# A change to a kernel

A Trainium2 kernel in raw Bass. Each change is traced through the code before it is run; then its result is given, and at the end why.

## The inputs

From the reference program:

~~~python
kernel_name = 'mk_conv_preact_d4_conv_nchw16_r4_534e66'
~~~

The reference program's inputs, by name, type and shape:

~~~text
x: float32 [8, 16, 32, 32]
L0_conv_W: float32 [4, 4, 48, 48, 3, 3]
L0_conv_b: float32 [4, 4, 48]
L1_conv_K: float32 [3, 3, 16, 16]
L3_conv_W: float32 [4, 4, 48, 48, 3, 3]
L3_conv_b: float32 [4, 4, 48]
~~~

## The kernel

This version passes the check below. Parts that the changes do not touch are left out, as marked.

~~~python
from contextlib import ExitStack
import numpy as np
import concourse.bass as bass
from concourse import mybir
F32 = mybir.dt.float32
F16 = mybir.dt.float16
ALU = mybir.AluOpType
ACT = mybir.ActivationFunctionType
AX = mybir.AxisListType
COLS, ROWS = 4, 4
N_GRID = COLS * ROWS
C = 16
RIGHT, UP, DOWN = range(3)
IMAGES, SIDE = 8, 32
HALVES = 2
NI = IMAGES // HALVES
PAIRS = SIDE // 2
PITCH = SIDE + 2
STORED = PAIRS + 1
PIX = PAIRS * SIDE
Q = 2 * C
TAPS = 6
NINE = 9
W_SCALE = 256.0
# ... lines 25 to 31 stand in the diff
    (3, 0): ("dve", ("act", "act", "dve", "dve")),
    (3, 1): ("dve", ("act", "act", "dve", "dve")),
    (3, 2): ("dve", ("act", "act", "dve", "dve")),
# ... lines 35 to 46 stand in the diff
ORDER = sorted(((c, r) for c in range(COLS) for r in range(ROWS)), key=lambda cr: (2 * cr[0] + cr[1], cr[0]))
def streams_in(c, r):
    if c == 0:
        return [DOWN]
    return [RIGHT] + [UP] * (r < ROWS - 1) + [DOWN] * (r > 0)
# ... lines 52 to 63 left out
IN_PLACE, TWO_PACKED, THREE, THREE_PACKED = range(4)
# ... lines 65 to 68 left out
    ins = streams_in(c, r)
# ... lines 70 to 82 left out
WEIGHTS = {
    IN_PLACE: (4 * Q, NINE, [(slice(0, 4 * Q), slice(0, NINE), slice(NINE, 2 * NINE))]),
    TWO_PACKED: (4 * Q, 3, [(slice(0, 4 * Q), slice(0, 3), slice(3, 6))]),
    THREE: (3 * Q, TAPS, [(slice(0, 3 * Q), slice(0, TAPS), slice(TAPS, 2 * TAPS))]),
    THREE_PACKED: (4 * Q, 2 * TAPS + 2, [(slice(3 * Q, 4 * Q), slice(0, 2 * TAPS), slice(0, 2 * TAPS)),
                                         (slice(0, 3 * Q), slice(2 * TAPS, 2 * TAPS + 2), slice(2 * TAPS, 2 * TAPS + 2))]),
# ... lines 89 to 95 stand in the diff
SETS = [("L0", c, r) for c, r in ORDER] + [("L1",) + CONV] + [("L3", c, r) for c, r in ORDER]
def set_shape(s):
    if s[0] == "L1":
        return 1, 1
    return len(streams_in(*s[1:])), len(streams_out(*s[1:]))
def width_of(s):
    return 4 * Q if scheme_of(s) == IN_PLACE else set_shape(s)[1] * Q
def scheme_of(s):
    return IN_PLACE if s[0] == "L1" else scheme(*s[1:])
def jobs_in(c, r):
    if c <= 0:
        return [(0, 4, 1, k) for k in range(NI if c == 0 else 1)]
    return [(first, count, tiles, k) for first, count, tiles in PARTS[len(streams_out(c, r))] for k in range(NI // tiles)]
def images_in(c, r, k):
    if c == 0:
        return [k]
    _, _, tiles, n = jobs_in(c, r)[k]
    return [t * (NI // tiles) + n for t in range(tiles)]
def lanes_of(c, r, stream):
# ... lines 115 to 118 left out
    for first, count, tiles in PARTS[len(outs)]:
        each = NI // tiles
        if first <= outs.index(stream) < first + count:
            return [(t * each, each, 128 // tiles * t + Q * (outs.index(stream) - first), slot) for t in range(tiles)]
        slot += each
def item_of(r, stream):
# ... lines 125 to 146 stand in the diff
            return ctx.enter_context(nc.sbuf_tensor(name, shape, dt))
        def sem(name):
            return ctx.enter_context(nc.semaphore(name))
        res = sb("res", [128, HALVES, PIX], F32)
        inp = [[sb(f"inp{b}{r}", [128, NI, 2, STORED, PITCH], F16) for r in range(ROWS)] for b in range(HALVES)]
        cell_rows = [[sb(f"cell_out{b}{k}", [128, 1 + NI * 2 * STORED, PITCH], F16) for k in range(2)] for b in range(HALVES)]
        cell_out = [[t[:, 1:].rearrange("p (i e a) x -> p i e a x", i=NI, e=2) for t in ts] for ts in cell_rows]
        normed_rows = [sb(f"normed16_{b}", [128, 1 + 2 * STORED, PITCH], F16) for b in range(HALVES)]
# ... lines 155 to 163 stand in the diff
        const = sb("const", [128, 257], F32)
        averager, partner, row_mask = const[:, 0:128], const[:, 128:256], const[:, 256:257]
        stat6 = sb("stat6", [128, HALVES, 6], F32)
        own = sb("own", [128, HALVES, 2], F32)
        mean, offset, share, var4, root, inverse, better, scale = (
# ... lines 169 to 179 stand in the diff
        zeroed = sem("zeroed")
# ... lines 181 to 195 stand in the diff
        shifts_moved = [sem(f"shifts_moved{b}") for b in range(HALVES)]
        packed_early = sem("packed_early")
        packed = sem("packed")
        dve_shift_done = sem("dve_shift_done")
        act_shift_done = sem("act_shift_done")
        dve_moved = sem("dve_moved")
        act_moved = sem("act_moved")
        pool_moved = {(b, r): sem(f"pool_moved{b}_{r}") for b in range(HALVES) for r in range(ROWS)}
        moved = {(b, r, s): sem(f"moved{b}_{r}_{s}") for b in range(HALVES) for r in range(ROWS) for s in range(3)}
# ... lines 205 to 220 stand in the diff
        def moves(st, queue="sp"):
            _, i, b = st
            _, c, r = SETS[i]
# ... lines 224 to 260 left out
        cell_no = {st: n for b in range(HALVES) for n, st in enumerate(halves[b])}
        cells = [st for st in program if st[0] == "cell"]
        packing = [st for st in cells if scheme(*SETS[st[1]][1:]) in (TWO_PACKED, THREE_PACKED)]
        packed_at = {}
        for st in packing:
# ... lines 266 to 285 left out
        for n, st in enumerate(late):
# ... lines 287 to 294 left out
        arrivals, left, copied_from = {}, {}, {}
        for st in cells:
            _, i, b = st
            _, c, r = SETS[i]
            if (c, r) != (0, 0):
                for s in streams_in(c, r) if c else []:
# ... lines 301 to 307 left out
                    else:
                        signal = arrival(b, r, s)
                        arrivals[st, s].append((signal, totals[signal.name]))
            for s in streams_out(c, r):
                tc, tr = target(c, r, s)
                signal = arrival(b, tr, s) if tc < COLS else None
# ... lines 314 to 320 left out
        for st in cells:
            if SETS[st[1]][1:] not in HIGH_ON_ACT + [(COLS - 1, ROWS - 1)]:
                for j in jobs[st]:
# ... lines 324 to 352 stand in the diff
                        sp.wait_ge(cell_written, emptied[jobs[st][k]][1])
                    bank_no = k
# ... lines 355 to 363 stand in the diff
        @block.gpsimd
        def _(pool):
            pool.memset(zeros[:, :], 0.0).then_inc(zeros_ready, 1)
            for b in range(HALVES):
                last = pool.memset(normed_rows[b][:, :, :], 0.0)
            last.then_inc(zeroed, 1)
            for b in range(HALVES):
                for r in range(ROWS):
                    pool.memset(inp[b][r][:, :, 0, 0:STORED:PAIRS, :], 0.0)
                    last = pool.memset(inp[b][r][:, :, 1, 0:STORED:PAIRS, :], 0.0)
                    if (b, r) in shifts:
                        last = pool.memset(shifts[b, r][:, :, 0:STORED:PAIRS, :], 0.0)
            last.then_inc(zeroed, 1)
# ... lines 377 to 401 left out
        def _(pe):
            def conv(st, k):
                _, i, b = st
                n_out = set_shape(SETS[i])[1]
                first, count, tiles, _ = jobs_in(*SETS[i][1:])[k]
                m = count * Q
                r = SETS[i][2]
                steps = products(scheme_of(SETS[i]))
                j = jobs[st][k]
                for n, (rows, plane, off, dx, block_no) in enumerate(steps):
                    if k == 0 and n == 0 and scheme_of(SETS[i]) == TWO_PACKED:
                        pe.wait_ge(packed, pack_no[st] - 1)
                    if k == 0 and st in pack_no and plane == 1 and steps[n - 1][1] != 1:
                        pe.wait_ge(packed, pack_no[st])
                    for t, image in enumerate(images_in(*SETS[i][1:], k)):
# ... lines 417 to 434 stand in the diff
                            if t == 0 and n == 0:
                                pe.wait_ge(high_split, entries.index((i, b)) + 1)
                            if t == 0 and plane == 1 and steps[n - 1][1] == 0:
                                pe.wait_ge(low_split, entries.index((i, b)) + 1)
                            source = normed_rows[b]
                        else:
                            rows = 1 + (2 * t + plane) * STORED
                            if n == 0:
                                pe.wait_ge(high_done, high_no[jobs[above][t]])
                            if plane == 1 and steps[n - 1][1] == 0:
                                pe.wait_ge(cell_written, emptied[jobs[above][t]][1])
# ... lines 446 to 452 stand in the diff
                            last.then_inc(sums_ready, 1)
# ... lines 454 to 506 stand in the diff
                if st in copied_before:
                    eng.wait_ge(cell_written, emptied[jobs[st][k]][1])
                    for (to, source), _ in copies(st, name):
                        last = copy(to, source)
                    last.then_inc(shift_done, 1)
            def even_rows(st, k):
                if st in copied_before:
                    eng.wait_ge(shift_done, copied_before[st] + 1)
                    for _, (to, source) in copies(st, name):
                        last = copy(to, source)
                    last.then_inc(done, 1)
            return shift, even_rows
        @block.scalar
        def _(act):
            shift, even_rows = copier(act, act.copy, "act")
# ... lines 522 to 575 stand in the diff
            def step(ins):
                done[0] += 1
                ins.then_inc(dve_step, 1)
                dve.wait_ge(dve_step, done[0])
# ... lines 580 to 644 stand in the diff
            def conv_add(st):
                b, j = st[2], jobs[st][0]
                y = bank[j % BANKS][:, :].rearrange("p (a x) -> p a x", a=PAIRS)
                r = res[:, b, :].rearrange("p (a x) -> p a x", a=PAIRS)
                dve.wait_ge(sums_ready, j + 1)
# ... lines 650 to 682 stand in the diff
                    r = SETS[i][2]
                    to = inp[b][r]
                    ins = streams_in(*SETS[i][1:])
                    waits = ins[1:2] if which == "early" else ins[-1:] if len(ins) == 3 else ins
                    for s in waits:
                        for signal, count in arrivals[st, s]:
                            dve.wait_ge(signal, count)
                    if which == "early":
                        dve.tensor_copy(to[3 * Q:4 * Q, :, 0], to[Q:2 * Q, :, 0]).then_inc(packed_early, 1)
                    elif len(ins) == 3:
                        dve.tensor_copy(to[3 * Q:4 * Q, :, 1], to[2 * Q:3 * Q, :, 0]).then_inc(packed, 1)
                    else:
                        for plane in range(2):
                            dve.tensor_copy(to[2 * Q:4 * Q, :, plane, 0:PAIRS],
                                            to[0:2 * Q, :, plane, 1:STORED]).then_inc(packed, 1)
            def cell(st):
                _, i, b = st
                last_cell = SETS[i][1:] == (COLS - 1, ROWS - 1)
                n = cell_no[st]
                if n >= 2:
                    for signal, count in left.get(halves[b][n - 2], []):
                        dve.wait_ge(signal, count)
                if n < 2:
                    dve.wait_ge(zeroed, 3)
                for k, j in enumerate(jobs[st]):
                    pack(st, k)
                    m = emptied[j][1] - 1
                    t = act_out[:, m % T_RING, :]
                    dve.wait_ge(act_bank_read, m + 1)
                    if last_cell:
                        dve.tensor_tensor(res[:, b, :], res[:, b, :], t, ALU.add).then_inc(cell_written, 1)
                        dve.wait_ge(cell_written, m + 1)
                    else:
                        t = t.rearrange("p (a x) -> p a x", a=PAIRS)
                        high = cell_out[b][n % 2][:, k, 0, 0:PAIRS, 1:1 + SIDE]
                        low = cell_out[b][n % 2][:, k, 1, 0:PAIRS, 1:1 + SIDE]
                        if SETS[i][1:] not in HIGH_ON_ACT:
                            dve.tensor_copy(high, t).then_inc(high_done, 1)
                            highs[0] += 1
                        if k:
                            shift(st, k - 1)
                        if SETS[i][1:] not in HIGH_ON_ACT:
                            dve.wait_ge(high_done, highs[0])
                        dve.tensor_tensor(low, t, high, ALU.subtract).then_inc(cell_written, 1)
                    if k:
                        even_rows(st, k - 1)
                shift(st, k)
                pack(st, len(jobs[st]))
                even_rows(st, k)
# ... lines 732 to 752 stand in the diff
    return np.ascontiguousarray(v.reshape(HALVES, 128, PIX))
def from_lanes(v):
    v = v.reshape(HALVES, NI, 2, C, PAIRS, SIDE).transpose(0, 1, 3, 4, 2, 5)
    return np.ascontiguousarray(v.reshape(IMAGES, C, SIDE, SIDE))
def in_place_set(w, outs):
    v = np.zeros((NI, 2, C, 3, 3, NI, 2, C), w.dtype)
    for t in range(NI):
        for n, o in enumerate(outs):
            part = w[o * C:o * C + C]
# ... lines 762 to 772 left out
        part = w[o * C:o * C + C].reshape(C, n_in, C, 3, 3)
        for off in range(2):
# ... lines 775 to 796 left out
    weights = np.zeros((len(SETS), 128, RAW_WIDTH), np.float32)
    biases = np.zeros((128, 8 * N_GRID), np.float32)
# ... lines 799 to 834 left out
~~~

## The check

Each version is built for the chip and then run in the instruction-level simulator with its race detector on. The run must end, and the outputs must be finite and agree with the reference within bounds. A version can fail by a data race, a semaphore race, a deadlock, NaN or inf, wrong values, a read of memory that it has not written, or a refusal by the build. The simulator fills memory that was never written with NaN and refuses most reads of bytes that still belong to an earlier tile. The race detector takes semaphore waits and drains, with what follows from them, as order. Queue order serves between TensorE's matmuls and transposes, except in the row-tile case below; on another engine it does not order a compute instruction's write after an earlier compute instruction's read, whatever the distance. It also counts as data races, when nothing orders them, two engines on one PSUM bank and 32-partition quadrant, reads included; two matmuls from different row tiles of one tiling mode into one bank and quadrant; and two Pool instructions in which different Q7 cores both read or both write the same 16 partitions, the cores being counted from each operand's start partition. A wait on an engine's compute instruction covers its earlier compute instructions. Most reads of SBUF or PSUM bytes last written under another tensor's name are refused, padding included.

## Change 1, to the kernel above

~~~diff
--- before.py
+++ after.py
@@ -25,7 +25,6 @@
 GN_EPS = 1e-05
 BANKS = 8
 T_RING = 4
-W_RING = 6
 RAW_RING = 3
 COPIED_COLS = (COLS - 1,)
 COPIED_BY = {
@@ -35,12 +34,13 @@
 }
 HIGH_ON_ACT = [(1, 1), (1, 2), (2, 1), (2, 2), (3, 0), (3, 2)]
 NOT_PACKED = [(3, 1), (3, 2)]
-WEIGHTS_AHEAD = 2
+AFTER = {(0, 0): [2], (0, 1): [3], (1, 0): [4], (1, 1): [5], (2, 1): [6], (3, 1): [7], (4, 1): [8], (5, 1): [16],
+         (6, 0): [9], (6, 1): [17], (7, 1): [10], (8, 1): [11], (9, 0): [18], (9, 1): [12], (10, 0): [13], (10, 1): [14],
+         (11, 1): [15],
+         (17, 0): [19], (17, 1): [20], (18, 0): [21], (18, 1): [22], (19, 1): [23], (20, 1): [24], (21, 1): [25],
+         (23, 0): [26], (23, 1): [27], (24, 1): [28], (26, 0): [29], (26, 1): [30], (27, 0): [31], (28, 1): [32]}
 BUSY_N = 256
-NORM_BUSY = (0, 8, 2)
-GATES_BUSY = 4
-CONV_BUSY = (14, 12)
-ENTRY_BUSY = (20, 0)
+ENTRY_BUSY = {0: 12}
 CELL_BUSY = {
     (1, 0, 0): 4, (1, 1, 0): 20, (3, 3, 1): 10,
 }
@@ -89,7 +89,8 @@
 }
 BLOCKS = 2 * TAPS + 2
 RAW_WIDTH = BLOCKS * 3 * Q
-W_WIDTH = 2 * NINE * 4 * Q
+SIZES = {"first": 2 * NINE * 4 * Q, "heavy": BLOCKS * 3 * Q, "light": 4 * TAPS * Q // 2}
+SLOTS = {"first": 4, "heavy": 3, "light": 4}
 PARTS = {1: [(0, 1, 4)], 2: [(0, 2, 2)], 3: [(0, 2, 2), (2, 1, 4)]}
 PACK_AHEAD = 2
 CONV = (-1, -1)
@@ -125,22 +126,19 @@
     return items(r).index(stream)
 def items(r):
     return sorted(streams_out(0, r), reverse=True)
-BOTH = None
-def halves_of(st):
-    return range(HALVES) if st[2] is BOTH else [st[2]]
+def size_of(s):
+    return {IN_PLACE: "first", THREE_PACKED: "heavy"}.get(scheme_of(s), "light")
 def program_order():
     def grid(first):
         return [("cell", i, b) for i in range(first, first + N_GRID) for b in range(HALVES)]
-    def entry(n):
-        return [("norm", n, BOTH), ("enter", n, 0), ("enter", n, 1)]
-    first, second = grid(0), grid(N_GRID + 1)
-    return ([("stats", 0, 0), ("stats", 0, 1)] + entry(0) + first[:-1] + [("stats", 1, 0), first[-1], ("stats", 1, 1)] +
-            entry(1) + [("conv", N_GRID, 0), ("stats", 2, 0), ("conv", N_GRID, 1), ("stats", 2, 1)] +
-            [("norm", 2, BOTH), ("gates", 2, BOTH)] + entry(3) + second)
+    entry = [("mean", 0, 0), ("var", 0, 0), ("mean", 0, 1), ("var", 0, 1)]
+    middle = [("mean", 1, 0), ("var", 1, 0), ("mean", 1, 1), ("var", 1, 1), ("conv", N_GRID, 0),
+              ("mean", 2, 0), ("var", 2, 0), ("gates", 2, 0), ("conv", N_GRID, 1),
+              ("mean", 3, 0), ("var", 3, 0), ("mean", 2, 1), ("var", 2, 1), ("gates", 2, 1),
+              ("mean", 3, 1), ("var", 3, 1)]
+    return entry + grid(0) + middle + grid(N_GRID + 1)
 def jobs_of(st):
-    if st[0] == "cell":
-        return len(jobs_in(*SETS[st[1]][1:]))
-    return {"norm": 2, "gates": 1, "conv": 1, "stats": 0, "enter": 0}[st[0]]
+    return len(jobs_in(*SETS[st[1]][1:])) if st[0] == "cell" else 1
 def build(nc, x, weights, biases, consts, out):
     with ExitStack() as ctx:
         def sb(name, shape, dt):
@@ -155,9 +153,10 @@
         normed16 = [t[:, 1:].rearrange("p (e a) x -> p e a x", e=2) for t in normed_rows]
         normed = sb("normed", [128, HALVES, PIX], F32)
         zeros = sb("zeros", [128, BUSY_N], F16)
+        warm = sb("warm", [128, 1], F32)
         act_out = sb("act_out", [128, T_RING, PIX], F32)
         raw = sb("raw", [128, RAW_RING, RAW_WIDTH], F32)
-        w16 = sb("w16", [128, W_RING, W_WIDTH], F16)
+        w16 = {size: [sb(f"w16_{size}{n}", [128, SIZES[size]], F16) for n in range(SLOTS[size])] for size in SIZES}
         shifts = {(b, r): sb(f"shifts{b}{r}", [3 * Q, NI, STORED, PITCH], F16)
                   for b in range(HALVES) for r in range(1, ROWS - 1)}
         bias = sb("bias", [128, 8 * COLS * ROWS], F32)
@@ -169,11 +168,14 @@
             sb(name, [128, HALVES], F32) for name in
             ("mean", "offset", "share", "var4", "root", "inverse", "better", "scale"))
         rowsum = sb("rowsum", [128, HALVES, SIDE], F32)
+        tokens = sb("tokens", [128, HALVES, SIDE], F32)
+        mean16 = sb("mean16", [128, HALVES], F32)
         prod = sb("prod", [128, HALVES, PIX], F32)
         gate = sb("gate", [128, HALVES, PAIRS], F32)
         bank = [ctx.enter_context(nc.psum_tensor(f"bank{i}", [128, PIX], F32)) for i in range(BANKS)]
         x_loaded = [sem(f"x_loaded{b}") for b in range(HALVES)]
         consts_loaded = sem("consts_loaded")
+        biases_loaded = sem("biases_loaded")
         raw_loaded = [sem(f"raw_loaded{i}") for i in range(RAW_RING)]
         raw_high = sem("raw_high")
         weights_ready = sem("weights_ready")
@@ -181,15 +183,15 @@
         zeros_ready = sem("zeros_ready")
         sums_ready = sem("sums_ready")
         act_bank_read = sem("act_bank_read")
-        dve_bank_read = sem("dve_bank_read")
+        dve_bank_read = [sem(f"dve_bank_read{b}") for b in range(HALVES)]
         high_done = sem("high_done")
         cell_written = sem("cell_written")
         dve_step = sem("dve_step")
-        stat_ready = sem("stat_ready")
-        var_ready = sem("var_ready")
-        root_ready = sem("root_ready")
-        rowsum_ready = sem("rowsum_ready")
-        gated = sem("gated")
+        stat_ready = [sem(f"stat_ready{b}") for b in range(HALVES)]
+        var_ready = [sem(f"var_ready{b}") for b in range(HALVES)]
+        root_ready = [sem(f"root_ready{b}") for b in range(HALVES)]
+        rowsum_ready = [sem(f"rowsum_ready{b}") for b in range(HALVES)]
+        stats_done = [sem(f"stats_done{b}") for b in range(HALVES)]
         high_split = sem("high_split")
         low_split = sem("low_split")
         stored = sem("stored")
@@ -205,16 +207,14 @@
         program = program_order()
         order = [(st, k) for st in program for k in range(jobs_of(st))]
         jobs = {st: [j for j, (o, _) in enumerate(order) if o == st] for st in program}
-        emptied, counts = {}, {act_bank_read: 0, dve_bank_read: 0}
+        emptied, counts = {}, {signal.name: 0 for signal in (act_bank_read, *dve_bank_read)}
         for st in program:
-            signal = act_bank_read if st[0] == "cell" else dve_bank_read
+            signal = act_bank_read if st[0] == "cell" else dve_bank_read[st[2]]
             for j in jobs[st]:
-                counts[signal] += 1
-                emptied[j] = (signal, counts[signal])
-        norms = [st for st in program if st[0] == "norm"]
-        gatings = [st for st in program if st[0] == "gates"]
+                counts[signal.name] += 1
+                emptied[j] = (signal, counts[signal.name])
         feeds = {0: 0, 1: N_GRID, 3: N_GRID + 1}
-        entries = [(feeds[n], b) for kind, n, b in program if kind == "enter"]
+        entries = [(feeds[n], b) for n in feeds for b in range(HALVES)]
         halves = {b: [st for st in program if st[0] == "cell" and st[2] == b] for b in range(HALVES)}
         def arrival(b, r, s):
             return pool_moved[b, r] if s == RIGHT else moved[b, r, s]
@@ -324,29 +324,36 @@
                     high_no[j] = len(high_no) + 1
         def written(st):
             return emptied[jobs[st][-1]][1]
-        def split_at(st):
-            kind, i, b = st
-            if kind == "conv" or kind == "cell" and b == HALVES - 1:
-                return [i + WEIGHTS_AHEAD] if b == HALVES - 1 and i + WEIGHTS_AHEAD < len(SETS) else []
-            return []
+        splits = [0, 1] + [i for at in AFTER for i in AFTER[at]]
+        split_no = {i: n + 1 for n, i in enumerate(splits)}
+        home, user, slot_of = {}, {}, {}
+        for i in splits:
+            size = size_of(SETS[i])
+            n = len([o for o in home if size_of(SETS[o]) == size])
+            home[i] = w16[size][n % SLOTS[size]]
+            user[i] = slot_of.get((size, n % SLOTS[size]))
+            slot_of[size, n % SLOTS[size]] = i
         block = ctx.enter_context(nc.Block())
         @block.sync
         def _(sp):
-            def load_weights(i):
+            def load_weights(p):
+                i = splits[p]
                 rows, blocks, _ = WEIGHTS[scheme_of(SETS[i])]
                 width = blocks * width_of(SETS[i])
-                if i >= RAW_RING:
-                    sp.wait_ge(weights_ready, i - RAW_RING + 1)
-                sp.dma_start(raw[0:rows, i % RAW_RING, 0:width], weights[i, 0:rows, 0:width]).then_inc(
-                    raw_loaded[i % RAW_RING], 16)
-            for b in range(HALVES):
-                sp.dma_start(res[:, b, :], x[b]).then_inc(x_loaded[b], 16)
+                if p >= RAW_RING:
+                    sp.wait_ge(weights_ready, p - RAW_RING + 1)
+                sp.dma_start(raw[0:rows, p % RAW_RING, 0:width], weights[i, 0:rows, 0:width]).then_inc(
+                    raw_loaded[p % RAW_RING], 16)
+            sp.dma_start(res[:, 0, :], x[0]).then_inc(x_loaded[0], 16)
             sp.dma_start(const[:, :], consts).then_inc(consts_loaded, 16)
-            sp.dma_start(bias[:, :], biases).then_inc(consts_loaded, 16)
-            for i in range(RAW_RING):
-                load_weights(i)
+            sp.dma_start(res[:, 1, :], x[1]).then_inc(x_loaded[1], 16)
+            sp.dma_start(bias[:, :], biases).then_inc(biases_loaded, 16)
             ahead = RAW_RING
-            for st in cells:
+            for at, st in enumerate(cells):
+                while at and ahead < len(splits) and split_no[splits[ahead - RAW_RING]] <= 2 + len(
+                        [i for o in cells[:at] for i in AFTER.get(o[1:], [])]):
+                    load_weights(ahead)
+                    ahead += 1
                 bank_no = -1
                 for k, signal, source, to in moves(st):
                     if k > bank_no:
@@ -355,9 +362,6 @@
                     sp.dma_start(to, source).then_inc(signal, 16)
                 if bank_no < len(jobs[st]) - 1:
                     sp.wait_ge(cell_written, written(st))
-                while st[2] == 0 and ahead < len(SETS) and ahead <= st[1] + RAW_RING:
-                    load_weights(ahead)
-                    ahead += 1
             for b in range(HALVES):
                 sp.dma_start(out[b], res[:, b, :]).then_inc(stored, 16)
             sp.wait_ge(stored, 16 * HALVES)
@@ -417,18 +421,30 @@
                         p, w = 128 // tiles * t, (block_no * n_out + first) * Q
                         source = shifts[b, r][0:rows, image] if plane == 2 else inp[b][r][0:rows, image, plane]
                         last = pe.matmul(bank[j % BANKS][p:p + m, :],
-                                         w16[0:rows, i % W_RING, w:w + m],
+                                         home[i][0:rows, w:w + m],
                                          source[:, off:off + PAIRS, dx:dx + SIDE],
                                          start=n == 0, stop=n == len(steps) - 1)
                 last.then_inc(sums_ready, 1)
-            def conv_in_place(st):
+            emitted = {}
+            def conv_in_place(st, end=3 * NINE):
                 _, i, b = st
                 r = SETS[i][2]
                 entered = (i, b) in entries
                 above = None if entered else next(o for o in halves[b] if SETS[o[1]] == (SETS[i][0], 0, r - 1))
                 steps = products(IN_PLACE)
                 tiles = [slice(0, 128)] if SETS[i] == ("L1",) + CONV else [slice(Q * t, Q * t + Q) for t in range(NI)]
-                for n, (_, plane, off, dx, block_no) in enumerate(steps):
+                begin = emitted.get(st, 0)
+                emitted[st] = end
+                if begin == 0:
+                    for j in jobs[st]:
+                        if j >= BANKS:
+                            pe.wait_ge(*emptied[j - BANKS])
+                    if st[0] == "cell" and entered:
+                        keep_busy(jobs[st][0], ENTRY_BUSY.get(i, 0) if b == 0 else 0)
+                    pe.wait_ge(raw_high, split_no[i])
+                for n, (_, plane, off, dx, block_no) in list(enumerate(steps))[begin:end]:
+                    if n == NINE:
+                        pe.wait_ge(weights_ready, split_no[i])
                     for t, lanes in enumerate(tiles):
                         if entered:
                             rows = 1 + plane * STORED
@@ -446,7 +462,7 @@
                             source = cell_rows[b][cell_no[above] % 2]
                         first = rows + off - 1
                         last = pe.matmul(bank[jobs[st][t] % BANKS][:, :],
-                                         w16[lanes, i % W_RING, block_no * 4 * Q:block_no * 4 * Q + 4 * Q],
+                                         home[i][lanes, block_no * 4 * Q:block_no * 4 * Q + 4 * Q],
                                          source[lanes, first:first + PAIRS, dx:dx + SIDE],
                                          start=n == 0, stop=n == len(steps) - 1)
                         if n == len(steps) - 1:
@@ -454,53 +470,78 @@
             def keep_busy(j, n):
                 for _ in range(n):
                     pe.matmul(bank[j % BANKS][:, 0:BUSY_N], zeros[:, 0:128], zeros[:, :], start=True, stop=True)
-            pe.wait_ge(zeros_ready, 1)
-            for j, (st, k) in enumerate(order):
-                kind, i, b = st
-                in_place = kind in ("cell", "conv") and scheme_of(SETS[i]) == IN_PLACE
-                if in_place and k:
-                    continue
-                for n in range(j, j + len(jobs[st]) if in_place else j + 1):
-                    if n >= BANKS:
-                        pe.wait_ge(*emptied[n - BANKS])
-                if kind == "norm":
-                    keep_busy(j, NORM_BUSY[0 if i == 0 else 1 if k == 0 else 2])
-                elif kind == "gates":
-                    keep_busy(j, GATES_BUSY)
-                elif kind == "conv":
-                    keep_busy(j, CONV_BUSY[b])
-                elif k == 0 and (i, b) in entries:
-                    keep_busy(j, ENTRY_BUSY[b])
-                elif k == 0:
-                    keep_busy(j, CELL_BUSY.get((SETS[i][1], SETS[i][2], b), 0))
-                if j == 0:
-                    pe.wait_ge(consts_loaded, 32)
-                if kind == "norm":
-                    pe.wait_ge(stat_ready, 2 * norms.index(st) + k + 1)
-                    h = halves_of(st)
-                    pe.matmul(bank[j % BANKS][:, 0:len(h)], averager, (share if k else own[:, :, 0])[:, h[0]:h[-1] + 1],
-                              start=True, stop=True).then_inc(sums_ready, 1)
-                elif kind == "gates":
-                    pe.wait_ge(rowsum_ready, gatings.index(st) + 1)
-                    h = halves_of(st)
-                    pe.matmul(bank[j % BANKS][:, 0:len(h) * SIDE], partner, rowsum[:, h[0]:h[-1] + 1, :].rearrange("p b x -> p (b x)"),
-                              start=True, stop=True).then_inc(sums_ready, 1)
-                else:
+            def statistic(st, data):
+                _, n, b = st
+                j = jobs[st][0]
+                if j >= BANKS:
+                    pe.wait_ge(*emptied[j - BANKS])
+                pe.wait_ge(stat_ready[b], 2 * n + (1 if st[0] == "mean" else 2))
+                pe.matmul(bank[j % BANKS][:, 0:1], averager, data, start=True, stop=True).then_inc(sums_ready, 1)
+            def group_mean(n, b):
+                statistic(("mean", n, b), own[:, b, 0:1])
+            def group_var(n, b):
+                statistic(("var", n, b), share[:, b:b + 1])
+            def partner_sums(st):
+                j, b = jobs[st][0], st[2]
+                pe.wait_ge(*emptied[j - BANKS])
+                pe.wait_ge(rowsum_ready[b], 1)
+                pe.matmul(bank[j % BANKS][:, 0:SIDE], partner, tokens[:, b, :], start=True, stop=True).then_inc(sums_ready, 1)
+            def grid_cell(st):
+                _, i, b = st
+                if scheme_of(SETS[i]) == IN_PLACE:
+                    conv_in_place(st)
+                    return
+                for k, j in enumerate(jobs[st]):
+                    pe.wait_ge(*emptied[j - BANKS])
                     if k == 0:
+                        keep_busy(j, CELL_BUSY.get((SETS[i][1], SETS[i][2], b), 0))
                         pe.wait_ge(zeroed, 2)
-                        pe.wait_ge(weights_ready, i + 1)
-                    if in_place:
-                        conv_in_place(st)
-                        continue
-                    for s in streams_in(*SETS[i][1:]) if k == 0 else []:
-                        for signal, count in arrivals[st, s]:
-                            pe.wait_ge(signal, count)
-                    if k == 0:
+                        pe.wait_ge(weights_ready, split_no[i])
+                        for s in streams_in(*SETS[i][1:]):
+                            for signal, count in arrivals[st, s]:
+                                pe.wait_ge(signal, count)
                         if st in early_no:
                             pe.wait_ge(packed_early, early_no[st])
                         if st in shift_no:
                             pe.wait_ge(shifts_moved[b], shift_no[st])
                     conv(st, k)
+            pe.wait_ge(zeros_ready, 1)
+            pe.wait_ge(consts_loaded, 16)
+            group_mean(0, 0)
+            group_var(0, 0)
+            group_mean(0, 1)
+            group_var(0, 1)
+            for st in cells[:2 * N_GRID]:
+                grid_cell(st)
+            convs = [("conv", N_GRID, b) for b in range(HALVES)]
+            root_cell = ("cell", N_GRID + 1, 0)
+            group_mean(1, 0)
+            group_var(1, 0)
+            group_mean(1, 1)
+            conv_in_place(convs[0], 5)
+            group_var(1, 1)
+            conv_in_place(convs[0])
+            conv_in_place(convs[1], 8)
+            group_mean(2, 0)
+            conv_in_place(convs[1], 13)
+            group_var(2, 0)
+            conv_in_place(convs[1], 24)
+            partner_sums(("gates", 2, 0))
+            conv_in_place(convs[1])
+            group_mean(3, 0)
+            group_var(3, 0)
+            group_mean(2, 1)
+            conv_in_place(root_cell, 1)
+            group_var(2, 1)
+            conv_in_place(root_cell, 8)
+            partner_sums(("gates", 2, 1))
+            conv_in_place(root_cell, 18)
+            group_mean(3, 1)
+            conv_in_place(root_cell, 23)
+            group_var(3, 1)
+            conv_in_place(root_cell)
+            for st in cells[2 * N_GRID + 1:]:
+                grid_cell(st)
         def copier(eng, copy, name):
             shift_done, done = copiers[name]
             def shift(st, k):
@@ -522,54 +563,62 @@
             def weights_high(i):
                 rows, blocks, _ = WEIGHTS[scheme_of(SETS[i])]
                 width = blocks * width_of(SETS[i])
-                act.wait_ge(raw_loaded[i % RAW_RING], 16 * (i // RAW_RING + 1))
-                if i >= W_RING:
-                    kind = "conv" if SETS[i - W_RING][0] == "L1" else "cell"
-                    act.wait_ge(sums_ready, jobs[kind, i - W_RING, HALVES - 1][-1] + 1)
-                act.activation(w16[0:rows, i % W_RING, 0:width], raw[0:rows, i % RAW_RING, 0:width], ACT.Copy,
+                p = split_no[i] - 1
+                act.wait_ge(raw_loaded[p % RAW_RING], 16 * (p // RAW_RING + 1))
+                if user[i] is not None:
+                    kind = "conv" if SETS[user[i]][0] == "L1" else "cell"
+                    act.wait_ge(sums_ready, jobs[kind, user[i], HALVES - 1][-1] + 1)
+                act.activation(home[i][0:rows, 0:width], raw[0:rows, p % RAW_RING, 0:width], ACT.Copy,
                                scale=W_SCALE).then_inc(raw_high, 1)
-            act.wait_ge(consts_loaded, 32)
-            for i in range(WEIGHTS_AHEAD):
-                weights_high(i)
-            n = 0
-            for st in program:
-                kind, i, b = st
-                if kind == "norm":
-                    act.wait_ge(var_ready, norms.index(st) + 1)
-                    h = slice(halves_of(st)[0], halves_of(st)[-1] + 1)
-                    act.activation(root[:, h], var4[:, h], ACT.Sqrt).then_inc(root_ready, 1)
-                elif kind == "cell":
-                    _, c, r = SETS[i]
-                    col = 4 * ((0 if i < N_GRID else N_GRID) + c * ROWS + r)
-                    part = [k if c == 0 else int(first > 0) for k, (first, _, _, _) in enumerate(jobs_in(c, r))]
-                    high_too = (c, r) in HIGH_ON_ACT and (c, r) != (COLS - 1, ROWS - 1)
+            def square_root(n, b):
+                act.wait_ge(var_ready[b], n + 1)
+                act.activation(root[:, b:b + 1], var4[:, b:b + 1], ACT.Sqrt).then_inc(root_ready[b], 1)
+            def evacuate(st):
+                _, i, b = st
+                _, c, r = SETS[i]
+                col = 4 * ((0 if i < N_GRID else N_GRID) + c * ROWS + r)
+                part = [k if c == 0 else int(first > 0) for k, (first, _, _, _) in enumerate(jobs_in(c, r))]
+                high_too = (c, r) in HIGH_ON_ACT
+                if high_too:
+                    for signal, count in left.get(halves[b][cell_no[st] - 2], []):
+                        act.wait_ge(signal, count)
+                for k, j in enumerate(jobs[st]):
+                    act.wait_ge(sums_ready, j + 1)
                     if high_too:
-                        if cell_no[st] < 2:
-                            act.wait_ge(zeroed, 3)
-                        else:
-                            for signal, count in left.get(halves[b][cell_no[st] - 2], []):
-                                act.wait_ge(signal, count)
-                    for k, j in enumerate(jobs[st]):
-                        act.wait_ge(sums_ready, j + 1)
-                        if high_too:
-                            act.activation(cell_out[b][cell_no[st] % 2][:, k, 0, 0:PAIRS, 1:1 + SIDE],
-                                           bank[j % BANKS][:, :].rearrange("p (a x) -> p a x", a=PAIRS), ACT.Relu,
-                                           bias=bias[:, col + part[k]:col + part[k] + 1], scale=1.0 / W_SCALE)
-                        if n >= T_RING:
-                            act.wait_ge(cell_written, n - T_RING + 1)
-                        act.activation(act_out[:, n % T_RING, :], bank[j % BANKS][:, :], ACT.Relu,
-                                       bias=bias[:, col + part[k]:col + part[k] + 1], scale=1.0 / W_SCALE).then_inc(act_bank_read, 1)
-                        n += 1
-                        if k > 1:
-                            even_rows(st, k - 2)
-                        if k:
-                            shift(st, k - 1)
-                    if k:
-                        even_rows(st, k - 1)
-                    shift(st, k)
-                    even_rows(st, k)
-                for s in split_at(st):
-                    weights_high(s)
+                        act.activation(cell_out[b][cell_no[st] % 2][:, k, 0, 0:PAIRS, 1:1 + SIDE],
+                                       bank[j % BANKS][:, :].rearrange("p (a x) -> p a x", a=PAIRS), ACT.Relu,
+                                       bias=bias[:, col + part[k]:col + part[k] + 1], scale=1.0 / W_SCALE)
+                    n = emptied[j][1] - 1
+                    if n >= T_RING:
+                        act.wait_ge(cell_written, n - T_RING + 1)
+                    act.activation(act_out[:, n % T_RING, :], bank[j % BANKS][:, :], ACT.Relu,
+                                   bias=bias[:, col + part[k]:col + part[k] + 1], scale=1.0 / W_SCALE).then_inc(act_bank_read, 1)
+                shift(st, k)
+                even_rows(st, k)
+                for i in AFTER.get(st[1:], []):
+                    weights_high(i)
+            for p in range(RAW_RING):
+                i = splits[p]
+                rows, blocks, _ = WEIGHTS[scheme_of(SETS[i])]
+                act.dma_start(raw[0:rows, p, 0:blocks * width_of(SETS[i])],
+                              weights[i, 0:rows, 0:blocks * width_of(SETS[i])]).then_inc(raw_loaded[p], 16)
+            act.wait_ge(zeros_ready, 1)
+            act.activation(warm[:, :], zeros[:, 0:1], ACT.Sqrt)
+            square_root(0, 0)
+            weights_high(0)
+            square_root(0, 1)
+            weights_high(1)
+            act.wait_ge(biases_loaded, 16)
+            for st in cells[:2 * N_GRID]:
+                evacuate(st)
+            square_root(1, 0)
+            square_root(1, 1)
+            square_root(2, 0)
+            square_root(3, 0)
+            square_root(2, 1)
+            square_root(3, 1)
+            for st in cells[2 * N_GRID:]:
+                evacuate(st)
         @block.vector
         def _(dve):
             done = [0]
@@ -580,65 +629,57 @@
             def weights_low(i):
                 _, blocks, lows = WEIGHTS[scheme_of(SETS[i])]
                 m = width_of(SETS[i])
-                f, w = (v.rearrange("p (k m) -> p k m", m=m) for v in (raw[:, i % RAW_RING, 0:blocks * m],
-                                                                       w16[:, i % W_RING, 0:W_WIDTH // m * m]))
-                dve.wait_ge(raw_high, i + 1)
+                size = SIZES[size_of(SETS[i])]
+                f, w = (v.rearrange("p (k m) -> p k m", m=m) for v in (raw[:, (split_no[i] - 1) % RAW_RING, 0:blocks * m],
+                                                                       home[i][:, 0:size // m * m]))
+                dve.wait_ge(raw_high, split_no[i])
                 for lanes, loaded, to in lows:
                     last = dve.scalar_tensor_tensor(w[lanes, to], f[lanes, loaded], W_SCALE, w[lanes, loaded],
                                                     ALU.mult, ALU.subtract)
                 last.then_inc(weights_ready, 1)
-            last_stats = {}
-            def stats(st):
-                _, n, b = st
+            def stats(n, b):
                 if n == 0:
                     dve.wait_ge(x_loaded[b], 16)
-                last_stats[b] = dve.bn_stats(stat6[:, b, :], res[:, b, :])
-            def norm(st):
-                n, h = st[1], halves_of(st)
-                mean_job, var_job = jobs[st]
-                hs = slice(h[0], h[-1] + 1)
-                step(last_stats[h[-1]])
-                for b in h:
-                    last = dve.bn_aggr(own[:, b, :], stat6[:, b, :])
-                last.then_inc(stat_ready, 1)
-                dve.wait_ge(sums_ready, mean_job + 1)
-                dve.tensor_copy(mean[:, hs], bank[mean_job % BANKS][:, 0:len(h)])
-                dve.tensor_tensor(offset[:, hs], own[:, hs, 0], bank[mean_job % BANKS][:, 0:len(h)],
-                                  ALU.subtract).then_inc(dve_bank_read, 1)
-                dve.wait_ge(dve_bank_read, emptied[mean_job][1])
-                for b in h:
-                    last = dve.scalar_tensor_tensor(share[:, b:b + 1], offset[:, b:b + 1], offset[:, b:b + 1],
-                                                    own[:, b, 1:2], ALU.mult, ALU.add)
-                last.then_inc(stat_ready, 1)
-                dve.wait_ge(sums_ready, var_job + 1)
-                dve.tensor_scalar(var4[:, hs], bank[var_job % BANKS][:, 0:len(h)], GN_EPS, 0.25,
-                                  ALU.add, ALU.mult).then_inc(dve_bank_read, 1)
-                dve.wait_ge(dve_bank_read, emptied[var_job][1])
-                dve.sem_inc(var_ready, 1)
-                if n == 0:
-                    for i in range(WEIGHTS_AHEAD):
-                        weights_low(i)
-                dve.wait_ge(root_ready, norms.index(st) + 1)
-                step(dve.reciprocal(inverse[:, hs], root[:, hs]))
-                for b in h:
-                    last = dve.scalar_tensor_tensor(better[:, b:b + 1], var4[:, b:b + 1], inverse[:, b:b + 1],
-                                                    root[:, b:b + 1], ALU.mult, ALU.add)
-                step(last)
-                step(dve.reciprocal(scale[:, hs], better[:, hs]))
-                if n not in feeds:
-                    for b in h:
-                        ins = normalise(b)
-                    step(ins)
+                dve.bn_stats(stat6[:, b, :], res[:, b, :]).then_inc(stats_done[b], 1)
+            def group_mean(n, b):
+                dve.wait_ge(stats_done[b], n + 1)
+                dve.bn_aggr(own[:, b, :], stat6[:, b, :]).then_inc(stat_ready[b], 1)
+            def group_var(n, b):
+                j = jobs["mean", n, b][0]
+                own_column = slice(b, b + 1)
+                dve.wait_ge(sums_ready, j + 1)
+                dve.tensor_copy(mean[:, own_column], bank[j % BANKS][:, 0:1])
+                dve.tensor_tensor(offset[:, own_column], own[:, b, 0:1], bank[j % BANKS][:, 0:1],
+                                  ALU.subtract).then_inc(dve_bank_read[b], 1)
+                dve.wait_ge(dve_bank_read[b], emptied[j][1])
+                dve.scalar_tensor_tensor(share[:, own_column], offset[:, own_column], offset[:, own_column],
+                                         own[:, b, 1:2], ALU.mult, ALU.add).then_inc(stat_ready[b], 1)
+            def group_root(n, b):
+                j = jobs["var", n, b][0]
+                dve.wait_ge(sums_ready, j + 1)
+                dve.tensor_scalar(var4[:, b:b + 1], bank[j % BANKS][:, 0:1], GN_EPS, 0.25,
+                                  ALU.add, ALU.mult).then_inc(dve_bank_read[b], 1)
+                dve.wait_ge(dve_bank_read[b], emptied[j][1])
+                dve.sem_inc(var_ready[b], 1)
+            def group_scale(n, b):
+                column = slice(b, b + 1)
+                dve.wait_ge(root_ready[b], n + 1)
+                step(dve.reciprocal(inverse[:, column], root[:, column]))
+                step(dve.scalar_tensor_tensor(better[:, column], var4[:, column], inverse[:, column],
+                                              root[:, column], ALU.mult, ALU.add))
+                step(dve.reciprocal(scale[:, column], better[:, column]))
             def normalise(b):
                 return dve.tensor_scalar(normed[:, b, :], res[:, b, :], mean[:, b:b + 1], scale[:, b:b + 1],
                                          ALU.subtract, ALU.mult)
-            def split(n, b):
+            def enter(n, b, meanwhile=None):
                 step(normalise(b))
                 e = entries.index((feeds[n], b)) + 1
                 t = normed[:, b, :].rearrange("p (a x) -> p a x", a=PAIRS)
                 high = normed16[b][:, 0, 0:PAIRS, 1:1 + SIDE]
-                dve.wait_ge(zeroed, 2)
+                dve.wait_ge(zeroed, 1)
                 dve.tensor_copy(high, t).then_inc(high_split, 1)
+                if meanwhile is not None:
+                    weights_low(meanwhile)
                 dve.wait_ge(high_split, e)
                 dve.tensor_tensor(normed16[b][:, 1, 0:PAIRS, 1:1 + SIDE], t, high, ALU.subtract).then_inc(low_split, 1)
                 dve.wait_ge(low_split, e)
@@ -650,33 +691,26 @@
                 step(dve.scalar_tensor_tensor(r[:, 0:PAIRS - 1, 0:SIDE - 1], y[:, 0:PAIRS - 1, 0:SIDE - 1],
                                               1.0 / W_SCALE, r[:, 0:PAIRS - 1, 0:SIDE - 1], ALU.mult, ALU.add))
                 dve.scalar_tensor_tensor(r[:, PAIRS - 1, 0:SIDE - 1], y[:, PAIRS - 1, 0:SIDE - 1], row_mask,
-                                         r[:, PAIRS - 1, 0:SIDE - 1], ALU.mult, ALU.add).then_inc(dve_bank_read, 1)
-                dve.wait_ge(dve_bank_read, emptied[j][1])
-            def gates(st):
-                j, h = jobs[st][0], halves_of(st)
-                t, pr = ([v[:, b, :].rearrange("p (a x) -> p a x", a=PAIRS) for b in range(HALVES)]
-                         for v in (normed, prod))
-                for b in h:
-                    last = dve.tensor_reduce(rowsum[:, b, :], t[b].rearrange("p a x -> p x a"), AX.X, ALU.add)
-                last.then_inc(rowsum_ready, 1)
+                                         r[:, PAIRS - 1, 0:SIDE - 1], ALU.mult, ALU.add).then_inc(dve_bank_read[b], 1)
+                dve.wait_ge(dve_bank_read[b], emptied[j][1])
+            def row_sums(b):
+                dve.tensor_reduce(rowsum[:, b, :], res[:, b, :].rearrange("p (a x) -> p x a", a=PAIRS), AX.X, ALU.add)
+                step(dve.tensor_scalar(mean16[:, b:b + 1], mean[:, b:b + 1], float(PAIRS), None, ALU.mult))
+            def token_sums(b):
+                dve.tensor_scalar(tokens[:, b, :], rowsum[:, b, :], mean16[:, b:b + 1], scale[:, b:b + 1],
+                                  ALU.subtract, ALU.mult).then_inc(rowsum_ready[b], 1)
+                step(normalise(b))
+            def gates(b):
+                j = jobs["gates", 2, b][0]
+                t, pr = (v[:, b, :].rearrange("p (a x) -> p a x", a=PAIRS) for v in (normed, prod))
                 dve.wait_ge(sums_ready, j + 1)
-                for b in h:
-                    total = bank[j % BANKS][:, (b - h[0]) * SIDE:(b - h[0] + 1) * SIDE].unsqueeze(1).broadcast_to([128, PAIRS, SIDE])
-                    last = dve.tensor_tensor(pr[b], t[b], total, ALU.mult)
-                last.then_inc(dve_bank_read, 1)
-                dve.wait_ge(dve_bank_read, emptied[j][1])
-                for b in h:
-                    last = dve.tensor_reduce(gate[:, b, :], pr[b], AX.X, ALU.add)
-                step(last)
-                for b in h:
-                    dots = gate[:, b, :].unsqueeze(2).broadcast_to([128, PAIRS, SIDE])
-                    last = dve.scalar_tensor_tensor(pr[b], dots, 0.0, t[b], ALU.is_gt, ALU.mult)
-                step(last)
-                for b in h:
-                    dve.tensor_tensor(res[:, b, :], res[:, b, :], prod[:, b, :], ALU.add).then_inc(gated, 1)
-                for b in h:
-                    dve.wait_ge(gated, b + 1)
-                    stats(("stats", 3, b))
+                total = bank[j % BANKS][:, 0:SIDE].unsqueeze(1).broadcast_to([128, PAIRS, SIDE])
+                dve.tensor_tensor(pr, t, total, ALU.mult).then_inc(dve_bank_read[b], 1)
+                dve.wait_ge(dve_bank_read[b], emptied[j][1])
+                step(dve.tensor_reduce(gate[:, b, :], pr, AX.X, ALU.add))
+                dots = gate[:, b, :].unsqueeze(2).broadcast_to([128, PAIRS, SIDE])
+                step(dve.scalar_tensor_tensor(pr, dots, 0.0, t, ALU.is_gt, ALU.mult))
+                step(dve.tensor_tensor(res[:, b, :], res[:, b, :], prod[:, b, :], ALU.add))
             def pack(at, bank_no):
                 for which, st in packed_at.get((at, bank_no), []):
                     _, i, b = st
@@ -732,21 +766,70 @@
                 pack(st, len(jobs[st]) + 1)
             highs = [0]
             shift, even_rows = copier(dve, dve.tensor_copy, "dve")
-            for st in program:
-                if st[0] == "stats":
-                    stats(st)
-                elif st[0] == "norm":
-                    norm(st)
-                elif st[0] == "enter":
-                    split(st[1], st[2])
-                elif st[0] == "gates":
-                    gates(st)
-                elif st[0] == "conv":
-                    conv_add(st)
-                else:
-                    cell(st)
-                for s in split_at(st):
-                    weights_low(s)
+            def grid_cell(st):
+                cell(st)
+                for i in AFTER.get(st[1:], []):
+                    weights_low(i)
+            stats(0, 0)
+            group_mean(0, 0)
+            stats(0, 1)
+            group_var(0, 0)
+            group_mean(0, 1)
+            group_root(0, 0)
+            group_var(0, 1)
+            group_scale(0, 0)
+            enter(0, 0, meanwhile=0)
+            group_root(0, 1)
+            group_scale(0, 1)
+            enter(0, 1)
+            weights_low(1)
+            for st in cells[:2 * N_GRID - 1]:
+                grid_cell(st)
+            stats(1, 0)
+            group_mean(1, 0)
+            group_var(1, 0)
+            grid_cell(cells[2 * N_GRID - 1])
+            group_root(1, 0)
+            stats(1, 1)
+            group_scale(1, 0)
+            group_mean(1, 1)
+            enter(1, 0)
+            group_var(1, 1)
+            group_root(1, 1)
+            group_scale(1, 1)
+            enter(1, 1)
+            conv_add(("conv", N_GRID, 0))
+            stats(2, 0)
+            group_mean(2, 0)
+            group_var(2, 0)
+            row_sums(0)
+            group_root(2, 0)
+            group_scale(2, 0)
+            token_sums(0)
+            gates(0)
+            stats(3, 0)
+            group_mean(3, 0)
+            conv_add(("conv", N_GRID, 1))
+            group_var(3, 0)
+            stats(2, 1)
+            group_root(3, 0)
+            group_mean(2, 1)
+            group_scale(3, 0)
+            enter(3, 0)
+            group_var(2, 1)
+            row_sums(1)
+            group_root(2, 1)
+            group_scale(2, 1)
+            token_sums(1)
+            gates(1)
+            stats(3, 1)
+            group_mean(3, 1)
+            group_var(3, 1)
+            group_root(3, 1)
+            group_scale(3, 1)
+            enter(3, 1)
+            for st in cells[2 * N_GRID:]:
+                grid_cell(st)
     return nc
 def to_lanes(x):
     v = x.reshape(HALVES, NI, C, PAIRS, 2, SIDE).transpose(0, 1, 4, 2, 3, 5)
~~~

### Trace

1. Hunks in order.
- Constants: `W_RING`, `WEIGHTS_AHEAD` and the busy tuples go; `AFTER` appears.
- `w16` becomes per-size slots: `SIZES` first/heavy/light, `SLOTS` 4/3/4.
- `program_order` has separate mean, var, gates and conv jobs per half.
- New tensors: `warm`, `tokens`, `mean16`. Several semaphores become per half; `biases_loaded` and `stats_done` are new.
- `emptied` counts `dve_bank_read` per half; `entries` are listed from `feeds`.
- `splits`, `split_no`, `home`, `user` are built; SP loads raw by split position, and ACT loads the first three.
- PE: `conv_in_place` may be emitted in pieces, with statistics between them; `zeroed` and `weights_ready` waits move.
- ACT: `evacuate` loses a `zeroed` wait; copies run after the job loop.
- DVE: statistics are per half; gates use `tokens`; an explicit order replaces the program loop.

2. Space. `w16` was 6·2304·2 = 27648 bytes per partition. It becomes 4·4608 + 3·2688 + 4·768 = 29568. The large tensors add up to about 203.5 KB (inp 73984, cell_rows 37264, shifts 18496, raw 16128 among them). Usable space is about 212.9 KB, so the margin exceeds 5 KiB.

3. Do slot widths suffice? "first" holds 18·128 = 2304. "heavy" holds 14·96 = 1344. "light" is 384: TWO_PACKED needs 6·m, so m ≤ 64; THREE needs 12·m, so m = 32. `streams_out` is left out. The inputs imply RIGHT to (c+1,r), UP to (c+1,r-1) and DOWN to (c,r+1), because `ORDER` sorts by 2c+r. Edge cells of columns 1 and 2 then have two outputs. For column 3 one output is inferred from the four-entry copy tuples and from the last cell's full add into `res`. Under that reading 384 fits exactly.

4. Slot reuse. Set indices: 0 (0,0), 1 (0,1), 2 (0,2), 3 (1,0), 4 (0,3), 5 (1,1), 6 (1,2), 9 (2,1), 10 (2,2), 16 the conv, 17 the second root. First slots: 0,1,2,4, then 16, 17, 18, 19, 21 replacing 0, 1, 2, 4, 16. Heavy: 5,6,9, then 10 replaces 5 after cell (7,1). Light: 3,7,8,11, then 15 replaces 11 after (11,1), and 32 replaces 28 after (28,1). Each waits `sums_ready, jobs[kind, user[i], HALVES - 1][-1] + 1`, and ACT has just evacuated that cell or a later one, so no wait is circular. DVE's low write follows `raw_high`, inheriting this order.

5. Raw ring. ACT fills p = 0..2. SP at p ≥ 3 waits `weights_ready` p-2. At `at` = 1 the bound is 2+1 = 3, so p = 3, 4, 5 load, needing values 1, 2, 3; value 3 is set 2, split after cell (0,0), which is finished without any later SP move. `AFTER` lists 31 sets, plus two is 33 = `len(SETS)`. Its key order follows program order, so ACT, DVE and `split_no` agree. Increments of one `raw_loaded` are separated by ACT's wait and `weights_ready`.

6. Does `sums_ready` still equal the job number plus one? Let m be the mean of (1,0). Jobs: var10 m+1, mean11 m+2, var11 m+3, conv0 m+4, mean20 m+5, var20 m+6, gates20 m+7, conv1 m+8, mean30 m+9, var30 m+10, mean21 m+11, var21 m+12, gates21 m+13, mean31 m+14, var31 m+15, root m+16..19. PE starts conv0 before var11 finishes, but increments only at n = 26, after var11. conv1 increments after gates20, root after var31. The completion order matches; TensorE matmuls complete in program order, as the Trainium skill's "TensorE: Matmul & The Clock Gate" states.

7. Do open accumulations share a bank with a statistic? Relative to m mod 8, conv1 is on 0 while 5, 6, 7 are used. Root is on 0..3 while var21 uses 4, gates21 5, mean31 6, var31 7. The "PSUM — Partial Sum Buffer" page says a first matmul clears bits over its bank and quadrants only, so partial sums survive. Root tiles use separate banks. Begin waits cover m+8..m+11.

8. Could root's wait for emptied[m+11] deadlock? That is `group_var(2, 1)`, after `enter(3, 0)`. `enter(3, 0)` needs root30, hence var30, which PE emits before root. mean21 is also emitted before root. var21, gates21, mean31 and var31 then each follow the DVE producer in order. For half 0: mean20 follows `conv_add` of conv0, emitted earlier; conv1 closes before mean30, while DVE reaches conv_add1 after `group_mean(3, 0)`. ACT's square roots 10, 11, 20, 30, 21, 31 equal DVE's `group_root` order.

9. `group_var(1, 0)` now precedes `grid_cell(cells[2 * N_GRID - 1])` on DVE and waits for mean10, which PE emits after the matmuls of that cell. Those need arrivals from (3,2) half 1, produced in an earlier DVE cell. They may also need a pack of (3,3) half 1. If `packed_at` put it inside that same cell, DVE and PE would block each other. The placement lines are left out; `PACK_AHEAD = 2` points to an earlier cell. This stays an open risk, not a finding.

10. Start. PE mean00, var00, mean01, var01 against DVE: stats00, mean00, stats01, var00, mean01, root00, var01, scale00. ACT root00 then `weights_high(0)` raises `raw_high` to 1, which `enter(0, 0, meanwhile=0)` awaits; root01 comes after that on DVE. ACT reaches `square_root(0, 1)` only after `weights_high(0)`. No cycle.

11. Removed waits. DVE waits `zeroed` 1, which covers both `normed_rows` memsets; `high_split` carries that to PE. Column-0 lower cells read `cell_rows`, whose DVE writer waited `zeroed, 3`. ACT's deleted wait applied only for `cell_no` < 2; the first `HIGH_ON_ACT` cell, (1,1), is number 5. ACT reads biases after `biases_loaded`; `row_mask` reaches DVE through PE's `consts_loaded` wait and `sums_ready`.

12. Early weight use. PE waits `raw_high` for the first nine steps and `weights_ready` at n = 9. The IN_PLACE `products` are left out; the first nine being high by high fits the three groups of nine. Low columns 9..17 are disjoint from the read columns 0..8.

13. DVE hazards. `offset`'s increment is awaited and covers the `mean` copy. `share`, `own` and `stat6` rewrites follow PE's answers by `sums_ready`. `mean16`'s step covers the reduce into `rowsum`; `tokens` is (sum − 16·mean)·scale, the row sum of the normalised values. `normed` rewrites follow `low_split` or a step. `normed16[0]` is rewritten in `enter(3, 0)` after `conv_add` awaited conv0. `warm` reads zeros after `zeros_ready`.

14. ACT copies now run once after the loop. Column 3 has one job under step 3's reading, so the count of `shift_done` and `done` is unchanged; other cells copy nothing.

15. Weighing. No certain fault appears. The riskiest new access is PE interleaving statistics into open accumulations and reading early high weights; `pe.wait_ge(*emptied[j - BANKS])` with distinct banks and `pe.wait_ge(raw_high, split_no[i])` close it. The remaining doubt is the hidden pack placement of step 9, which would be a deadlock. The forecast is a pass.

Verdict before the run: it passes the check (chance of passing: 79 in 100).

### Result

The version passed the check. It also gave the right result on a Trainium2 chip.

## Why change 1 passed

A near version failed with a data race:

~~~text
RaceCondition: Single-core race (core 0)
READ(inverse) without proper synchronization with prior op WRITE(inverse) which is DVE instruction #297, but this READ is only synchronized with DVE instructions through #296.
Prior Instruction I-8198 : DVE Reciprocal wait:S[root_ready0]>=2 out=[dt.float32@inverse_set:[[2, 128], [1, 1]]] in=[dt.float32@root_set:[[2, 128], [1, 1]]]  update:S[dve_step]++1
[cut]
~~~

From that version to this one:

~~~diff
--- before.py
+++ after.py
@@ -192,4 +192,5 @@
         root_ready = [sem(f"root_ready{b}") for b in range(HALVES)]
         rowsum_ready = [sem(f"rowsum_ready{b}") for b in range(HALVES)]
+        stats_done = [sem(f"stats_done{b}") for b in range(HALVES)]
         high_split = sem("high_split")
         low_split = sem("low_split")
@@ -637,11 +638,10 @@
                                                     ALU.mult, ALU.subtract)
                 last.then_inc(weights_ready, 1)
-            last_stats = {}
             def stats(n, b):
                 if n == 0:
                     dve.wait_ge(x_loaded[b], 16)
-                last_stats[b] = dve.bn_stats(stat6[:, b, :], res[:, b, :])
+                dve.bn_stats(stat6[:, b, :], res[:, b, :]).then_inc(stats_done[b], 1)
             def group_mean(n, b):
-                step(last_stats[b])
+                dve.wait_ge(stats_done[b], n + 1)
                 dve.bn_aggr(own[:, b, :], stat6[:, b, :]).then_inc(stat_ready[b], 1)
             def group_var(n, b):
~~~

The easiest break is `dve_step`. `step` assumes that the instruction it is given is the newest to increment the semaphore: it raises `done[0]`, attaches the increment and waits for that count.

The near version called `step(last_stats[b])` late. DVE issues `stats(1, 1)`, then `group_scale(1, 0)`, then `group_mean(1, 1)`. So the earlier `bn_stats` carried a `dve_step` increment that was counted only after the three steps of `group_scale`. Its increment could meet the wait meant for `reciprocal(inverse…)`, one count early. The message fits: Reciprocal #297 waits on `root_ready0` at 2, so n = 1, half 0, and the read of `inverse` is ordered only through #296, likely that `bn_stats`; the reader is likely the `scalar_tensor_tensor` into `better`.

Here `bn_stats` increments `stats_done[b]` and `group_mean` waits for `n + 1`, so every `dve_step` increment sits on the instruction issued just before its own wait. The rule is the code's counting plus the check's: on DVE a same-engine read after a write needs a wait or an explicit drain.

In the kernel before the change, `norm` stepped only `last_stats[h[-1]]`, with no other `step` between that statistic and its use.

The trace in hindsight. Steps 4 to 8 decided the forecast: the weight slots, 33 splits, job order m to m+19, banks and waits recount correctly. The trace missed the closest risk: step 13 covers `stat6` rewrites but never the `bn_stats` to `bn_aggr` order through `stats_done`, nor the `dve_step` counts around `group_scale(1, 0)`. Steps 3, 9, 12 and 14 rested on left-out lines. The run settles step 9's doubt: no deadlock arose from the pack placement.

To carry over. When calls on one engine are reordered around a helper that counts semaphore increments, check that each increment is attached to the instruction issued in that count's place; one attached later to an older instruction lets a wait pass early.
